# A change to a kernel

A Trainium2 kernel in Tile for eight cores. Each change is traced through the code before it is run; then its result is given, and at the end why.

## The inputs

From the reference program:

~~~python
kernel_name = 'mk_adj_preln_d4_adj_r2_de08dc'
~~~

The reference program's inputs, by name, type and shape, before any split over the cores:

~~~text
x: bfloat16 [8, 1024, 256]
adj: bfloat16 [1024, 1024]
L0_gnn_weight: bfloat16 [256, 256]
L0_gnn_bias: bfloat16 [256]
L1_gnn_weight: bfloat16 [256, 256]
L1_gnn_bias: bfloat16 [256]
L2_gnn_w_qkv: bfloat16 [256, 768]
L2_gnn_w_proj: bfloat16 [256, 256]
L2_gnn_b_proj: bfloat16 [256]
L2_gnn_ln_gamma: bfloat16 [256]
L2_gnn_ln_beta: bfloat16 [256]
L3_gnn_Wq: bfloat16 [256, 256]
L3_gnn_bq: bfloat16 [256]
L3_gnn_Wk: bfloat16 [256, 256]
L3_gnn_bk: bfloat16 [256]
L3_gnn_Wv: bfloat16 [256, 256]
L3_gnn_bv: bfloat16 [256]
L3_gnn_Wo: bfloat16 [256, 256]
L3_gnn_bo: bfloat16 [256]
~~~

## The kernel

This version passes the check below. Lines that stand in the diff are not repeated here, as marked.

~~~python
from concourse import mybir
import concourse.bass as bass
from concourse.masks import make_identity
F32 = mybir.dt.float32
BF = mybir.dt.bfloat16
AF = mybir.ActivationFunctionType
ALU = mybir.AluOpType
AX = mybir.AxisListType
NT = 8
H2 = 512
SCALE = 32.0 ** -0.5
LAG = 3
def input_shard_spec():
    return {"x": (("core_a", "core_b", "hbm"), None, None)}
def kernel(tc, ins, outs):
    nc = tc.nc
    with (
        tc.sbuf_pool(name="c", bufs=1) as c,
        tc.sbuf_pool(name="w", bufs=2) as w,
        tc.sbuf_pool(name="pp", bufs=3) as pp,
        tc.psum_pool(name="ps", bufs=3) as ps,
        tc.psum_pool(name="po", bufs=1) as po,
    ):
        nc.scalar.preload_act_table_set("natural_log_exp_and_others")
        def const(shape, dt, name, tag=None, bufs=1):
            return c.tile(shape, dt, name=name, tag=tag or name, bufs=bufs)
        x_bf = const([128, NT, 256], BF, "x_bf")
        nc.sync.dma_start(out=x_bf[:], in_=ins["x"][0].rearrange("(p t) d -> p t d", t=NT))
        adj = const([128, NT, 1024], BF, "adj", "A")
        adj_src = ins["adj"][:, :].rearrange("(p t) m -> p t m", t=NT)
        for t in range(NT):
            (nc.scalar if t % 2 == 0 else nc.sync).dma_start(out=adj[:, t, :], in_=adj_src[:, t, :])
        ident = const([128, 128], BF, "ident")
        make_identity(nc, ident[:])
        ones = const([128, 128], BF, "ones")
        nc.gpsimd.memset(ones[:], 1.0)
        zeros = const([128, 512], BF, "zeros")
        nc.vector.memset(zeros[:], 0.0)
        eps = const([128, 1], F32, "eps")
        nc.gpsimd.memset(eps[:], 1e-5)
        mhalf = const([128, 4], F32, "mhalf")
        nc.gpsimd.memset(mhalf[:], -0.5)
        def load_w(name, ncols):
            t_ = const([128, 2, ncols], BF, "W" + name)
            nc.sync.dma_start(out=t_[:], in_=ins[name][:, :].rearrange("(k p) o -> p k o", p=128))
            return t_
        def load_bc(name):
# ... lines 48 to 57 stand in the diff
            f_ = const([128, 2], F32, "F" + name)
# ... lines 59 to 70 stand in the diff
        Wk = load_w("L3_gnn_Wk", 256)
        Wv = load_w("L3_gnn_Wv", 256)
# ... lines 73 to 80 stand in the diff
            n = len(srcs)
            st = w.tile([128, n, 6], F32, name="st" + tag)
            mv = w.tile([128, n, 2], F32, name="mv" + tag)
            for i in range(n):
                nc.vector.bn_stats(st[:, i, :], srcs[i])
            for i in range(n):
                nc.vector.bn_aggr(mv[:, i, :], st[:, i, :])
            rs = w.tile([128, n], F32, name="rs" + tag)
            nc.scalar.activation(rs[:], mv[:, :, 1], AF.Ln, bias=eps[:])
            nc.scalar.activation(rs[:], rs[:], AF.Exp, scale=-0.5)
            if rowscale is not None:
                nc.vector.tensor_tensor(rs[:], rs[:], rowscale, op=ALU.mult)
            nb = w.tile([128, n], F32, name="nb" + tag)
            nc.vector.scalar_tensor_tensor(nb[:], mv[:, :, 0], -1.0, rs[:], op0=ALU.mult, op1=ALU.mult)
            return rs, nb
        def ln_stats(srcs, tag):
            n = len(srcs)
            st = w.tile([128, n, 6], F32, name="st" + tag)
            mv = w.tile([128, n, 2], F32, name="mv" + tag)
            for i in range(n):
                nc.vector.bn_stats(st[:, i, :], srcs[i])
            for i in range(n):
                nc.vector.bn_aggr(mv[:, i, :], st[:, i, :])
            rs = w.tile([128, n], F32, name="rs" + tag)
            nc.gpsimd.tensor_scalar(rs[:], mv[:, :, 1], 1e-5, None, op0=ALU.add)
            nc.gpsimd.tensor_tensor(rs[:], rs[:], mhalf[:, 0:n], op=ALU.pow)
            return mv, rs
        def ln_bias(mv, rs, tag):
            nb = w.tile([128, mv.shape[1]], F32, name="nb" + tag)
            nc.vector.scalar_tensor_tensor(nb[:], mv[:, :, 0], -1.0, rs[:], op0=ALU.mult, op1=ALU.mult)
            return nb
        def ln_relu(src, dst, hf, rowscale=None, steady=False):
            ts = range(hf * 4, hf * 4 + 4)
            rs, nb = ln_coeffs([src[:, t, :] for t in ts], "h", None if rowscale is None else rowscale[:, hf * 4 : hf * 4 + 4])
            for i, t in enumerate(ts):
                sc, bi = rs[:, i : i + 1], nb[:, i : i + 1]
                if steady:
                    eng = nc.gpsimd if i % 2 else nc.vector
                    eng.tensor_scalar(dst[:, t, :], src[:, t, :], sc, bi, op0=ALU.mult, op1=ALU.add)
                elif i % 2 == 0:
                    nc.scalar.activation(dst[:, t, :], src[:, t, :], AF.Relu, scale=sc, bias=bi)
                else:
                    nc.vector.tensor_scalar(dst[:, t, :], src[:, t, :], sc, bi, op0=ALU.mult, op1=ALU.add)
                    nc.vector.tensor_scalar(dst[:, t, :], dst[:, t, :], 0.0, None, op0=ALU.max)
        evac_i = [0]
        def evac(dst, src, both=True):
            evac_i[0] += 1
            if both and evac_i[0] % 2:
                nc.scalar.activation(dst, src, AF.Copy)
# ... lines 130 to 136 stand in the diff
        ET = const([128, NT, 1024], BF, "ET")
        x1 = const([128, NT, 256], F32, "x1", "xx", 2)
        x1b = x1
        h1 = const([128, NT, 256], BF, "h1", "hh", 2)
        x2 = const([128, NT, 256], F32, "x2", "xx", 2)
        x2b = x2
        rdeg = const([128, NT], F32, "rdeg")
        dpos = const([128, NT], F32, "dpos")
        def transpose_adj(t0):
            tp = psum(BF)
            for a in range(2):
                blk = adj[:, t0 + a, :].rearrange("p (q s) -> p s q", s=NT)
                for s in range(NT):
                    nc.tensor.transpose(tp[:, a, s * 128 : (s + 1) * 128], blk[:, s, :], ident[:])
            return tp
        def adj_evac(t0, tp):
            for a in range(2):
                t = t0 + a
                dst, src = adjT[:, :, t * 128 : (t + 1) * 128], tp[:, a, :].rearrange("p (s q) -> p s q", s=NT)
                if a == 0:
                    nc.scalar.activation(dst, src, AF.Copy)
                else:
                    nc.vector.tensor_copy(dst, src)
        def degree(t):
            junk = w.tile([128, 1024], BF, name="junk", tag="df")
            nc.scalar.activation(junk[:], adj[:, t, :], AF.Copy, accum_out=deg[:, t : t + 1])
        def row_max():
            n = 512
            src = adj
            while n >= 64:
                nc.vector.tensor_tensor(ET[:, :, 0:n], src[:, :, 0:n], src[:, :, n : 2 * n], op=ALU.max)
                src = ET
                n //= 2
            nc.vector.reduce_max(amx[:].unsqueeze(2), ET[:, :, 0:64], axis=AX.X)
        def mask_rows(t):
            nc.vector.tensor_scalar(maskT[:, t, :], adjT[:, t, :], 0.0, None, op0=ALU.not_equal)
        def e_diff(t):
            nc.vector.tensor_scalar(adj[:, t, :], adj[:, t, :], amx[:, t : t + 1], None, op0=ALU.subtract)
        def e_rows(t):
            tp = po.tile([128, 1024], BF, name="O" if t % 2 else "Z")
            blk = adj[:, t, :].rearrange("p (q s) -> p s q", s=NT)
            for s in range(NT):
                nc.tensor.transpose(tp[:, s * 128 : (s + 1) * 128], blk[:, s, :], ident[:])
            nc.scalar.activation(ET[:, :, t * 128 : (t + 1) * 128], tp[:].rearrange("p (s q) -> p s q", s=NT), AF.Exp, scale=1e9)
        def y_mm(yp, h, nh, ms, ds=(0, 1)):
            for d in ds:
                for m in ms:
                    nc.tensor.matmul(
                        yp[:, d, :], lhsT=h[:, m, d * 128 : (d + 1) * 128], rhs=adjT[:, m, nh * H2 : (nh + 1) * H2],
                        start=(m == 0), stop=(m == NT - 1),
                    )
        def y_evac(yp, act=False):
            yT = w.tile([128, 2, 512], BF, name="yT")
            if act:
                nc.scalar.activation(yT[:, 0, :], yp[:, 0, :], AF.Copy)
            else:
# ... lines 193 to 213 stand in the diff
                nc.vector.scalar_tensor_tensor(
                    x2[:, t, :], zp[:, i // 2, (i % 2) * 256 : (i % 2 + 1) * 256], rdeg[:, t : t + 1], x1b[:, t, :], op0=ALU.mult, op1=ALU.add
                )
        def ln1(hf):
# ... lines 218 to 275 stand in the diff
            tps.append(transpose_adj(2))
            ln_relu(x_bf, h0, 1)
            adj_evac(2, tps[1])
            for t in (4, 6):
                adj_evac(t, transpose_adj(t))
            for t in range(5):
                degree(t)
            yp0, yp1 = psum(), psum()
            y_mm(yp0, h0, 0, range(8))
            row_max()
            yT0 = y_evac(yp0)
# ... lines 287 to 293 stand in the diff
            nc.scalar.activation(rdeg[:], rdeg[:], AF.Exp, scale=-0.5)
            nc.vector.tensor_tensor(rdeg[:], rdeg[:], dpos[:], op=ALU.mult)
            for t in range(0, 4):
                e_diff(t)
            fin0(0, zp0)
# ... lines 299 to 305 stand in the diff
                y_mm(yps[nh], h1, nh, range(4))
            fin0(1, zp1)
            ln1(1)
            y_mm(yps[0], h1, 0, range(4, 8))
            y_mm(yps[1], h1, 1, range(4, 8))
            for t in range(4, NT):
                e_diff(t)
            e_rows(1)
# ... lines 314 to 526 stand in the diff
~~~

## The check

Each version is built for the chip and then run in the instruction-level simulator with its race detector on. The run must end, and the outputs must be finite and agree with the reference within bounds. A version can fail by a data race, a semaphore race, a deadlock, NaN or inf, wrong values, a read of memory that it has not written, or a refusal by the build. The simulator fills memory that was never written with NaN and refuses most reads of bytes that still belong to an earlier tile. Tile gives a tile its slot at its first write; tiles of one tag take their slots in the order in which the code first writes them, while other ready work may be reordered; a deadlock over slots is found when the kernel is built. The race detector takes semaphore waits and drains, with what follows from them, as order. Queue order serves between TensorE's matmuls and transposes, except in the row-tile case below; on another engine it does not order a compute instruction's write after an earlier compute instruction's read, whatever the distance. It also counts as data races, when nothing orders them, two engines on one PSUM bank and 32-partition quadrant, reads included; two matmuls from different row tiles of one tiling mode into one bank and quadrant; and two Pool instructions in which different Q7 cores both read or both write the same 16 partitions, the cores being counted from each operand's start partition. A wait on an engine's compute instruction covers its earlier compute instructions. Most reads of SBUF or PSUM bytes last written under another tensor's name are refused, padding included.

## Change 1, to the kernel above

~~~diff
--- before.py
+++ after.py
@@ -48,10 +48,6 @@
             t_ = const([128, 256], BF, "B" + name)
             nc.sync.dma_start(out=t_[:], in_=ins[name][:].unsqueeze(0).broadcast_to([128, 256]))
             return t_
-        def load_row(name):
-            t_ = const([1, 256], BF, "R" + name)
-            nc.sync.dma_start(out=t_[:], in_=ins[name][:].unsqueeze(0))
-            return t_
         def load_col(name):
             t_ = const([128, 2], BF, "C" + name)
             nc.sync.dma_start(out=t_[:], in_=ins[name][:].rearrange("(k p) -> p k", p=128))
@@ -59,12 +55,12 @@
             nc.gpsimd.tensor_copy(f_[:], t_[:])
             return f_
         W0 = load_w("L0_gnn_weight", 256)
-        b0 = load_row("L0_gnn_bias")
+        b0 = load_bc("L0_gnn_bias")
         W1 = load_w("L1_gnn_weight", 256)
         b1 = load_bc("L1_gnn_bias")
         Wqkv = load_w("L2_gnn_w_qkv", 768)
         Wp = load_w("L2_gnn_w_proj", 256)
-        bp = load_row("L2_gnn_b_proj")
+        bp = load_bc("L2_gnn_b_proj")
         gam = load_bc("L2_gnn_ln_gamma")
         bet = load_bc("L2_gnn_ln_beta")
         Wq = load_w("L3_gnn_Wq", 256)
@@ -73,8 +69,8 @@
         Wo = load_w("L3_gnn_Wo", 256)
         bq = load_col("L3_gnn_bq")
         bk = load_col("L3_gnn_bk")
-        bv = load_row("L3_gnn_bv")
-        bo = load_row("L3_gnn_bo")
+        bv = load_bc("L3_gnn_bv")
+        bo = load_bc("L3_gnn_bo")
         def psum(dt=F32):
             return ps.tile([128, 2, 512 if dt == F32 else 1024], dt, name="S", tag="S")
         def ln_coeffs(srcs, tag, rowscale=None):
@@ -130,7 +126,7 @@
             else:
                 nc.vector.tensor_copy(dst, src)
         h0 = const([128, NT, 256], BF, "h0", "hh", 2)
-        adjT = const([128, NT, 1024], BF, "adjT")
+        adjT = const([128, NT, 1024], BF, "adjT", "AT")
         deg = const([128, NT], F32, "deg")
         maskT = const([128, NT, 1024], BF, "maskT", "M")
         amx = const([128, NT], F32, "amx")
@@ -193,21 +189,18 @@
                 nc.vector.tensor_copy(yT[:, 0, :], yp[:, 0, :])
             nc.scalar.activation(yT[:, 1, :], yp[:, 1, :], AF.Copy)
             return yT
-        def gconv_z(yT, W, nh, brow):
+        def gconv_z(yT, W, nh):
             zp = psum()
             for i in range(4):
                 o_ = zp[:, i // 2, (i % 2) * 256 : (i % 2 + 1) * 256]
                 for d in range(2):
-                    nc.tensor.matmul(o_, lhsT=yT[:, d, i * 128 : (i + 1) * 128], rhs=W[:, d, :], start=(d == 0), stop=(d == 1 and brow is None))
-                if brow is not None:
-                    nc.tensor.matmul(o_, lhsT=ones[0:1, :], rhs=brow[0:1, :], start=False, stop=True)
+                    nc.tensor.matmul(o_, lhsT=yT[:, d, i * 128 : (i + 1) * 128], rhs=W[:, d, :], start=(d == 0), stop=(d == 1))
             return zp
         def fin0(nh, zp):
             for a in range(2):
                 t = nh * 4 + a * 2
-                nc.vector.tensor_tensor(
-                    x1[:, t : t + 2, :].rearrange("p t d -> p (t d)"), zp[:, a, :], x_bf[:, t : t + 2, :].rearrange("p t d -> p (t d)"), op=ALU.add
-                )
+                dst = x1[:, t : t + 2, :].rearrange("p t d -> p (t d)")
+                nc.vector.tensor_tensor(dst, zp[:, a, :], dst, op=ALU.add)
         def fin1(nh, zp):
             for i in range(4):
                 t = nh * 4 + i
@@ -218,58 +211,44 @@
             ln_relu(x1, h1, hf, rowscale=rdeg)
             for t in range(hf * 4, hf * 4 + 4):
                 nc.gpsimd.tensor_tensor(x1b[:, t, :], x1[:, t, :], b1[:], op=ALU.add)
-        def qkv(hbuf, T, t0, nt, wq, wk, wv, cols, bvrow, relu, both):
-            hT, QT, KT, V = T
-            n = nt * 128
-            ns = slice(t0 * 128, t0 * 128 + n)
-            def do_t():
-                tp = psum(BF)
-                for d in range(2):
-                    for i in range(nt):
-                        nc.tensor.transpose(tp[:, d, i * 128 : (i + 1) * 128], hbuf[:, t0 + i, d * 128 : (d + 1) * 128], ident[:])
-                for d in range(2):
-                    if relu:
-                        nc.vector.tensor_scalar(hT[:, d, ns], tp[:, d, 0:n], 0.0, None, op0=ALU.max)
-                    else:
-                        evac(hT[:, d, ns], tp[:, d, 0:n], both)
-            def do_qk(dst, wt, bi):
+        def qkv2_first():
+            hT, QT, KT, V = T2
+            tp = psum(BF)
+            for d in range(2):
+                for i in range(4):
+                    nc.tensor.transpose(tp[:, d, i * 128 : (i + 1) * 128], h2[:, i, d * 128 : (d + 1) * 128], ident[:])
+            for d in range(2):
+                evac(hT[:, d, 0:H2], tp[:, d, 0:512])
+            for dst, c0 in ((KT, 256), (QT, 0)):
                 qp = psum()
                 for g in range(2):
                     for d in range(2):
-                        nc.tensor.matmul(qp[:, g, 0:n], lhsT=wt(d)[:, g * 128 : (g + 1) * 128], rhs=hT[:, d, ns], start=(d == 0), stop=(d == 1))
+                        nc.tensor.matmul(
+                            qp[:, g, :], lhsT=Wqkv[:, d, c0 + g * 128 : c0 + (g + 1) * 128], rhs=hT[:, d, 0:H2], start=(d == 0), stop=(d == 1)
+                        )
                 for g in range(2):
-                    if cols is None:
-                        evac(dst[:, g, ns], qp[:, g, 0:n], both)
-                    else:
-                        nc.vector.tensor_scalar(dst[:, g, ns], qp[:, g, 0:n], cols[bi][:, g : g + 1], None, op0=ALU.add)
-            def do_v():
-                vp = psum()
-                for i in range(nt):
-                    t = t0 + i
-                    o_ = vp[:, i // 2, (i % 2) * 256 : (i % 2 + 1) * 256]
-                    for d in range(2):
-                        nc.tensor.matmul(o_, lhsT=hT[:, d, t * 128 : (t + 1) * 128], rhs=wv(d), start=(d == 0), stop=(d == 1 and bvrow is None))
-                    if bvrow is not None:
-                        nc.tensor.matmul(o_, lhsT=ones[0:1, :], rhs=bvrow[0:1, :], start=False, stop=True)
-                for a in range(nt // 2):
-                    evac(V[:, t0 + a * 2 : t0 + a * 2 + 2, :].rearrange("p t d -> p (t d)"), vp[:, a, :], both)
-            return [do_t, lambda: do_qk(KT, wk, 1), lambda: do_qk(QT, wq, 0), do_v]
-        def qkv_tiles(tag):
-            return (
-                const([128, 2, 1024], BF, "hT" + tag, "hT", 1), const([128, 2, 1024], BF, "QT" + tag, "QT", 2),
-                const([128, 2, 1024], BF, "KT" + tag, "KT", 2), const([128, NT, 256], BF, "V" + tag, "V", 2),
-            )
+                    evac(dst[:, g, 0:H2], qp[:, g, :])
+            vp = psum()
+            for i in range(4):
+                for d in range(2):
+                    nc.tensor.matmul(
+                        vp[:, i // 2, (i % 2) * 256 : (i % 2 + 1) * 256], lhsT=hT[:, d, i * 128 : (i + 1) * 128], rhs=Wqkv[:, d, 512:768],
+                        start=(d == 0), stop=(d == 1),
+                    )
+            for a in range(2):
+                evac(V[:, a * 2 : a * 2 + 2, :].rearrange("p t d -> p (t d)"), vp[:, a, :])
         h2 = const([128, NT, 256], BF, "h2", "hh", 2)
-        T2 = qkv_tiles("2")
-        side = []
-        unit_i = [0]
-        def qkv2(hf):
-            return qkv(h2, T2, hf * 4, 4, lambda d: Wqkv[:, d, 0:256], lambda d: Wqkv[:, d, 256:512], lambda d: Wqkv[:, d, 512:768], None, None, hf == 1, hf == 0)
+        T2 = (
+            const([128, 2, 1024], BF, "hT2", "hT"), const([128, 2, 1024], BF, "QT2"),
+            const([128, 2, 1024], BF, "KT2"), const([128, NT, 256], BF, "V2"),
+        )
         ET_ = mybir.EngineType
         with tc.manual_schedule(engines={ET_.PE, ET_.DVE, ET_.Activation}):
             warm = psum()
             for i in range(8):
                 nc.tensor.matmul(warm[:, i % 2, :], lhsT=ones[:], rhs=zeros[:], start=True, stop=True)
+            for t in range(NT):
+                nc.gpsimd.tensor_tensor(x1[:, t, :], x_bf[:, t, :], b0[:], op=ALU.add)
             tps = [transpose_adj(0)]
             ln_relu(x_bf, h0, 0)
             adj_evac(0, tps[0])
@@ -287,7 +266,7 @@
             y_mm(yp1, h0, 1, range(8), (0,))
             for t in range(5, 8):
                 degree(t)
-            zp0 = gconv_z(yT0, W0, 0, b0)
+            zp0 = gconv_z(yT0, W0, 0)
             nc.vector.tensor_scalar(dpos[:], deg[:], 0.0, None, op0=ALU.is_gt)
             nc.vector.tensor_scalar(rdeg[:], deg[:], 1e-18, None, op0=ALU.max)
             nc.scalar.activation(rdeg[:], rdeg[:], AF.Ln)
@@ -299,7 +278,7 @@
             y_mm(yp1, h0, 1, range(8), (1,))
             yT1 = y_evac(yp1, True)
             ln1(0)
-            zp1 = gconv_z(yT1, W0, 1, b0)
+            zp1 = gconv_z(yT1, W0, 1)
             e_rows(0)
             yps = [psum(), psum()]
             for nh in range(2):
@@ -314,213 +293,387 @@
             for t in range(NT):
                 mask_rows(t)
             yT0 = y_evac(yps[0])
-            zp0 = gconv_z(yT0, W1, 0, None)
+            zp0 = gconv_z(yT0, W1, 0)
             yT1 = y_evac(yps[1], True)
             fin1(0, zp0)
-            zp1 = gconv_z(yT1, W1, 1, None)
+            zp1 = gconv_z(yT1, W1, 1)
             ln_relu(x2, h2, 0)
             fin1(1, zp1)
             for t in range(2, NT):
                 e_rows(t)
-            fs = qkv2(0)
-            fs[0]()
-            fs[1]()
-            fs[2]()
-            fs[3]()
+            qkv2_first()
             mv, rs = ln_stats([x2[:, t, :] for t in range(4, 8)], "t4")
             nb = ln_bias(mv, rs, "t4")
             for i in range(4):
                 t = 4 + i
                 nc.vector.tensor_scalar(h2[:, t, :], x2[:, t, :], rs[:, i : i + 1], nb[:, i : i + 1], op0=ALU.mult, op1=ALU.add)
-        for i, f in enumerate(qkv2(1)):
-            side.append((7 + 2 * i, f))
-        for t in range(NT):
-            nc.gpsimd.tensor_tensor(x2b[:, t, :], x2[:, t, :], bet[:], op=ALU.add)
+        PE, ACT, DVE, POOL = "PE", "ACT", "DVE", "POOL"
+        class Slots:
+            def __init__(self, tiles):
+                self.free = [(0.0, i, t_) for i, t_ in enumerate(tiles)]
+            def when(self):
+                return min(self.free)[0] if self.free else None
+            def take(self):
+                it = min(self.free)
+                self.free.remove(it)
+                return it
+        class Hold:
+            def __init__(self, slots, readers):
+                self.slots, self.readers, self.until, self.item = slots, readers, 0.0, None
+            @property
+            def tile(self):
+                return self.item[2]
+        class Task:
+            def __init__(self, engs, fn, deps=(), prio=0, takes=(), gives=(), rule=None):
+                self.__dict__.update(locals())
+                self.end = None
+                self.eng = None
+                tasks.append(self)
+        tasks = []
+        clock = {PE: 0.0, ACT: 0.0, DVE: 0.0, POOL: 0.0}
+        handles = {PE: nc.tensor, ACT: nc.scalar, DVE: nc.vector, POOL: nc.gpsimd}
+        def start_time(k, e):
+            t_ = clock[e]
+            for d in k.deps:
+                if d.end is None:
+                    return None
+                t_ = max(t_, d.end + (0.2 if d.eng != e else 0.0 if e == PE else 0.12))
+            for h in k.takes:
+                w_ = h.slots.when()
+                if w_ is None:
+                    return None
+                t_ = max(t_, w_ + 0.2)
+            if k.rule is not None and not k.rule(k, e, t_):
+                return None
+            return t_
+        def run_schedule():
+            while tasks:
+                best = None
+                opts = {}
+                for k in tasks:
+                    for e, dur in k.engs:
+                        st = start_time(k, e)
+                        if st is not None:
+                            opts.setdefault(e, []).append((st, k, dur))
+                            if best is None or st < best[0]:
+                                best = (st, e)
+                st, e = best
+                _, _, i = min((k.prio, s_, i) for i, (s_, k, d) in enumerate(opts[e]) if s_ <= st + 0.1)
+                st, k, dur = opts[e][i]
+                for h in k.takes:
+                    h.item = h.slots.take()
+                k.end = st + dur
+                k.eng = e
+                clock[e] = k.end
+                k.fn(handles[e])
+                for h in k.gives:
+                    h.readers -= 1
+                    h.until = max(h.until, k.end)
+                    if h.readers == 0:
+                        h.slots.free.append((h.until, h.item[1], h.item[2]))
+                tasks.remove(k)
         x3 = const([128, NT, 256], F32, "x3", "xx", 2)
         h3 = const([128, NT, 256], BF, "h3", "hh", 2)
-        T3 = qkv_tiles("3")
-        def proj(OT, Wt, brow, nt):
-            op_ = psum()
-            for i in range(nt):
-                o_ = op_[:, i // 2, (i % 2) * 256 : (i % 2 + 1) * 256]
+        T3all = const([128, 8, 1024], BF, "T3all", "AT")
+        T3 = (
+            const([128, 2, 1024], BF, "hT3", "hT"), T3all[:, 0:2, :], T3all[:, 2:4, :],
+            T3all[:, 4:6, :].rearrange("p a (t d) -> p (a t) d", d=256),
+        )
+        NPM = 24
+        PSUM_S = Slots([psum() for _ in range(3)])
+        PMS = Slots([pp.tile([128, 2, 512], BF, name="PM%d" % i, tag="PM%d" % i, bufs=1) for i in range(NPM)])
+        O, Z = po.tile([128, 512], F32, name="O"), po.tile([128, 512], F32, name="Z")
+        def projections(h_src, dep, T, t0, wk, wq, wv, cols, bvt, relu, K, Q, Vd):
+            hT, QT, KT, V = T
+            ns = slice(t0 * 128, t0 * 128 + 256)
+            s1, s2, s3 = Hold(PSUM_S, 1), Hold(PSUM_S, 2), Hold(PSUM_S, 1)
+            def tr(_):
+                tp = s1.tile[:].bitcast(BF)
+                for d in range(2):
+                    for i in range(2):
+                        nc.tensor.transpose(tp[:, 0, (d * 2 + i) * 128 : (d * 2 + i + 1) * 128], h_src[:, t0 + i, d * 128 : (d + 1) * 128], ident[:])
+            def tr_ev(_):
+                src = s1.tile[:].bitcast(BF)[:, 0, 0:512].rearrange("p (d n) -> p d n", d=2)
+                if relu:
+                    nc.vector.tensor_scalar(hT[:, :, ns], src, 0.0, None, op0=ALU.max)
+                else:
+                    nc.vector.tensor_copy(hT[:, :, ns], src)
+            def kq(_):
+                for a, wt in enumerate((wk, wq)):
+                    for g in range(2):
+                        for d in range(2):
+                            nc.tensor.matmul(
+                                s2.tile[:, a, g * 256 : (g + 1) * 256], lhsT=wt(d)[:, g * 128 : (g + 1) * 128], rhs=hT[:, d, ns],
+                                start=(d == 0), stop=(d == 1),
+                            )
+            def kq_ev(a, dst):
+                def f(_):
+                    src = s2.tile[:, a, :].rearrange("p (g n) -> p g n", g=2)
+                    if cols is None:
+                        nc.vector.tensor_copy(dst[:, :, ns], src)
+                    else:
+                        nc.vector.tensor_tensor(dst[:, :, ns], src, cols[a][:].unsqueeze(2).broadcast_to([128, 2, 256]), op=ALU.add)
+                return f
+            def v(_):
+                for i in range(2):
+                    for d in range(2):
+                        nc.tensor.matmul(
+                            s3.tile[:, 0, i * 256 : (i + 1) * 256], lhsT=hT[:, d, (t0 + i) * 128 : (t0 + i + 1) * 128], rhs=wv(d),
+                            start=(d == 0), stop=(d == 1),
+                        )
+            def v_ev(_):
+                src = s3.tile[:, 0, :].rearrange("p (t d) -> p t d", t=2)
+                if bvt is None:
+                    nc.vector.tensor_copy(V[:, t0 : t0 + 2, :], src)
+                else:
+                    nc.vector.tensor_tensor(V[:, t0 : t0 + 2, :], src, bvt[:].unsqueeze(1).broadcast_to([128, 2, 256]), op=ALU.add)
+            k = Task([(PE, 0.4)], tr, [dep], 1000, [s1])
+            k = kt_ = Task([(DVE, 0.35)], tr_ev, [k], 1, gives=[s1])
+            k = Task([(PE, 1.1)], kq, [k], 1000, [s2])
+            ke = Task([(DVE, 0.6)], kq_ev(0, KT), [k], 1, gives=[s2])
+            qe = Task([(DVE, 0.6)], kq_ev(1, QT), [k], 1, gives=[s2])
+            k = Task([(PE, 0.6)], v, [kt_], 1001, [s3])
+            ve = Task([(DVE, 0.6)], v_ev, [k], 1, gives=[s3])
+            for t in (t0, t0 + 1):
+                K[t], Q[t], Vd[t] = ke, qe, ve
+        class Done:
+            def __init__(self, end, eng):
+                self.end, self.eng = end, eng
+        x2b_done = {}
+        for t in range(NT):
+            x2b_done[t] = Task([(POOL, 0.63)], lambda _, t=t: nc.gpsimd.tensor_tensor(x2b[:, t, :], x2[:, t, :], bet[:], op=ALU.add), [], 5)
+        K2, Q2, V2d = {}, {}, {}
+        for t in range(4):
+            K2[t] = Q2[t] = V2d[t] = Done(0.0, DVE)
+        for t0 in (4, 6):
+            projections(
+                h2, Done(2.5, DVE), T2, t0, lambda d: Wqkv[:, d, 256:512], lambda d: Wqkv[:, d, 0:256], lambda d: Wqkv[:, d, 512:768],
+                None, None, False, K2, Q2, V2d,
+            )
+        K3, Q3, V3d = {}, {}, {}
+        class Pass:
+            pass
+        order = []
+        sent = []
+        def pv_pass():
+            for p in order:
+                if p.pv_left:
+                    return p
+            return None
+        def make_passes(T, K, Q, Vd, mask, t0, nt, groups, tail):
+            hT, QT, KT, V = T
+            nq = nt * 128
+            q0 = t0 * 128
+            OT = []
+            ps2 = []
+            for g in range(2):
+                p = Pass()
+                p.pv_left = NT
+                p.cnt = 0
+                p.out = 0
+                p.pvs = []
+                ps2.append(p)
+                order.append(p)
+            prev = {ps2[0]: order[-3] if len(order) > 2 else None, ps2[1]: ps2[0]}
+            def add_step(p, g, kts):
+                nk = len(kts)
+                pms = [Hold(PMS, 1), Hold(PMS, 1)]
+                masks = []
+                for hp in range(2):
+                    sh = Hold(PSUM_S, 1)
+                    pm = pms[hp]
+                    def smm(_, hp=hp, sh=sh):
+                        p.out += 1
+                        for jj in range(2):
+                            j = hp * 2 + jj
+                            sl = slice(32 * j, 32 * j + 32)
+                            for ki, kt in enumerate(kts):
+                                nc.tensor.matmul(
+                                    sh.tile[:, jj, ki * nq : (ki + 1) * nq], lhsT=KT[sl, g, kt * 128 : (kt + 1) * 128],
+                                    rhs=QT[sl, g, q0 : q0 + nq], start=True, stop=True,
+                                )
+                    def ex(_, sh=sh, pm=pm):
+                        nc.scalar.activation(pm.tile[:], sh.tile[:], AF.Exp, scale=SCALE)
+                    def mk(eng, pm=pm):
+                        m_ = mask[:, kts[0] : kts[-1] + 1, q0 : q0 + nq].unsqueeze(1).broadcast_to([128, 2, nk, nq])
+                        v_ = pm.tile[:].rearrange("p a (k q) -> p a k q", k=nk)
+                        eng.tensor_tensor(v_, v_, m_, op=ALU.mult)
+                    def may(k_, e, t_):
+                        cur = pv_pass()
+                        return cur is p or sum(q_.out for q_ in order if q_ is not cur) < NPM - 12
+                    n_s[0] += 1
+                    a = Task([(PE, 0.33)], smm, [K[t] for t in kts] + [Q[t0 + i] for i in range(nt)], n_s[0], [sh, pm], rule=may)
+                    b = Task([(ACT, 0.904)], ex, [a], n_s[0], gives=[sh])
+                    c_ = Task([(DVE, 0.61), (POOL, 2.08)], mk, [b], 3000 + n_s[0], rule=mask_rule)
+                    c_.is_mask = True
+                    masks.append(c_)
+                def pv(_):
+                    for ki, kt in enumerate(kts):
+                        for dst, is_o in ((O, True), (Z, False)):
+                            for j in range(4):
+                                hh = g * 4 + j
+                                sl = slice(32 * j, 32 * j + 32)
+                                nc.tensor.matmul(
+                                    dst[sl, 0:nq], lhsT=V[:, kt, hh * 32 : hh * 32 + 32] if is_o else ones[:, 0:32],
+                                    rhs=pms[j // 2].tile[:, j % 2, ki * nq : (ki + 1) * nq],
+                                    start=(p.cnt == 0), stop=(p.cnt == NT - 1),
+                                )
+                        p.cnt += 1
+                    p.out -= 2
+                    p.pv_left -= nk
+                def turn(k_, e, t_):
+                    return pv_pass() is p
+                deps = masks + [Vd[t] for t in kts]
+                if prev[p] is not None:
+                    deps.append(prev[p].norm)
+                p.pvs.append(Task([(PE, 0.62)], pv, deps, 2000 + n_s[0], gives=pms, rule=turn))
+            def add_norm(p, g):
+                nb_ = nq // 32
+                big = nq / 512.0
+                st = {}
+                def n0(_):
+                    st["zt"] = w.tile([128, 512], F32, name="zt", bufs=1)
+                    nc.vector.transpose(st["zt"][:, 0:nq], Z[:, 0:nq])
+                def n1(_):
+                    st["rzs"] = w.tile([128, 16], F32, name="rzs")
+                    nc.vector.reciprocal(st["rzs"][:, 0:nb_], st["zt"][:, 0:nq].rearrange("p (b r) -> p b r", r=32)[:, :, 0])
+                def n2(_):
+                    st["rz"] = w.tile([128, 512], F32, name="rz", bufs=1)
+                    nc.vector.transpose(st["rz"][:, 0:nq], st["rzs"][:, 0:nb_].unsqueeze(2).broadcast_to([128, nb_, 32]))
+                def n3(_):
+                    if not OT:
+                        OT.append(w.tile([128, 2, 512], BF, name="OT"))
+                    nc.vector.tensor_tensor(OT[0][:, g, 0:nq], O[:, 0:nq], st["rz"][:, 0:nq], op=ALU.mult)
+                k = Task([(DVE, 0.06 + 0.54 * big)], n0, p.pvs, 0)
+                k = Task([(DVE, 0.17)], n1, [k], 0)
+                k = Task([(DVE, 0.06 + 0.54 * big)], n2, [k], 0)
+                p.norm = Task([(DVE, 0.06 + 0.54 * big)], n3, [k], 0)
+            for g in range(2):
+                add_norm(ps2[g], g)
+            for gr in groups:
                 for g in range(2):
-                    nc.tensor.matmul(o_, lhsT=OT[:, g, i * 128 : (i + 1) * 128], rhs=Wt[:, g, :], start=(g == 0), stop=False)
-                nc.tensor.matmul(o_, lhsT=ones[0:1, :], rhs=brow[0:1, :], start=False, stop=True)
-            return [op_]
-        ready = set()
-        def later(*steps):
-            u = unit_i[0]
-            for du, f in steps:
-                u += du
-                side.append((u, f))
-        def tail2(t0, nt, OT):
+                    for kts in gr:
+                        add_step(ps2[g], g, kts)
+            for i in range(0, nt, 2):
+                tail(t0 + i, OT, i, [ps2[0].norm, ps2[1].norm])
+        n_s = [0]
+        def mask_rule(k, e, t_):
+            if e == DVE:
+                return True
+            if sent:
+                return False
+            older = [m for m in tasks if getattr(m, "is_mask", False) and m.deps[0].end is not None and m.deps[0].end <= t_ and m.prio < k.prio]
+            return len(older) >= 1
+        def ln_tasks(src, mid, deps, tag):
             k = {}
-            tag = "t%d" % nt
-            def p0():
-                ops = proj(OT, Wp, bp, nt)
-                o = w.tile([128, 4, 256], BF, name="to", bufs=1)[:, 0:nt, :]
-                for a in range(nt // 2):
-                    nc.vector.tensor_copy(o[:, 2 * a : 2 * a + 2, :].rearrange("p t d -> p (t d)"), ops[0][:, a, :])
-                k["mv"], k["rs"] = ln_stats([o[:, i, :] for i in range(nt)], tag)
-                s1 = w.tile([128, 4, 256], F32, name="ts", bufs=1)[:, 0:nt, :]
-                for i in range(nt):
-                    nc.gpsimd.tensor_tensor(s1[:, i, :], o[:, i, :], x2b[:, t0 + i, :], op=ALU.add)
-                k["o"], k["s1"] = o, s1
-            def p1():
-                o, s1, rs = k["o"], k["s1"], k["rs"]
-                nb = ln_bias(k["mv"], rs, tag)
-                for i in range(nt):
-                    nc.vector.tensor_scalar(o[:, i, :], o[:, i, :], rs[:, i : i + 1], nb[:, i : i + 1], op0=ALU.mult, op1=ALU.add)
-                nc.vector.tensor_tensor(o, o, gam[:].unsqueeze(1).broadcast_to([128, nt, 256]), op=ALU.mult)
-                nc.vector.tensor_tensor(x3[:, t0 : t0 + nt, :], s1, o, op=ALU.add)
-                k["mv"], k["rs"] = ln_stats([x3[:, t0 + i, :] for i in range(nt)], tag)
-            def p2():
-                rs = k["rs"]
-                nb = ln_bias(k["mv"], rs, tag)
-                for i in range(nt):
-                    eng = nc.gpsimd if i % 2 else nc.vector
-                    eng.tensor_scalar(h3[:, t0 + i, :], x3[:, t0 + i, :], rs[:, i : i + 1], nb[:, i : i + 1], op0=ALU.mult, op1=ALU.add)
-            fs = qkv(h3, T3, t0, nt, lambda d: Wq[:, d, :], lambda d: Wk[:, d, :], lambda d: Wv[:, d, :], (bq, bk), bv, True, False)
-            later((2, p0), (nt // 2 + 2, p1), (nt // 2 + 2, p2), (2, fs[0]), (1, fs[1]), (1, fs[2]), (1, lambda: (fs[3](), ready.update(range(t0, t0 + nt)))))
-        everyB = []
-        def tail3(t0, nt, OT):
-            later((3, lambda: tail3_a(t0, nt, OT)))
-        def tail3_a(t0, nt, OT):
-            ops = proj(OT, Wo, bo, nt)
-            mine = w.tile([128, nt, 256], BF, name="mine%d" % nt)
-            for a in range(nt // 2):
-                nc.vector.tensor_tensor(mine[:, 2 * a : 2 * a + 2, :].rearrange("p t d -> p (t d)"), ops[0][:, a, :],
-                    x3[:, t0 + 2 * a : t0 + 2 * a + 2, :].rearrange("p t d -> p (t d)"), op=ALU.add)
-            if t0 == 0:
-                every = const([128, 8, nt * 256], BF, "everyA", "A")
-            else:
-                if t0 == 4:
-                    everyB.append(const([128, 2, 8, 512], BF, "everyB", "M"))
-                every = everyB[0][:, t0 // 2 - 2]
-            with tc.collective(replica_groups=[list(range(8))], shared_outs=[every[:]], sems=1) as cc:
-                (recv,) = cc.sems
-                cc.remote_dma_broadcast_einops(
-                    every[:], mine[:].rearrange("p a b -> p (a b)"), remote_sem=recv, repeat="R p f -> S p R f"
+            def stats(_):
+                st = w.tile([128, 2, 6], F32, name="st" + tag)
+                k["mv"] = w.tile([128, 2, 2], F32, name="mv" + tag)
+                for i in range(2):
+                    nc.vector.bn_stats(st[:, i, :], src(i))
+                for i in range(2):
+                    nc.vector.bn_aggr(k["mv"][:, i, :], st[:, i, :])
+            def rstd(_):
+                k["rs"] = w.tile([128, 2], F32, name="rs" + tag)
+                nc.gpsimd.tensor_scalar(k["rs"][:], k["mv"][:, :, 1], 1e-5, None, op0=ALU.add)
+                nc.gpsimd.tensor_tensor(k["rs"][:], k["rs"][:], mhalf[:, 0:2], op=ALU.pow)
+            def bias(_):
+                k["nb"] = w.tile([128, 2], F32, name="nb" + tag)
+                nc.vector.scalar_tensor_tensor(k["nb"][:], k["mv"][:, :, 0], -1.0, k["rs"][:], op0=ALU.mult, op1=ALU.mult)
+            a = Task([(DVE, 0.95)], stats, deps, 2)
+            b = Task([(POOL, 0.95)], rstd, [a], 0)
+            return Task([(DVE, 0.08)], bias, [b], 2), k
+        def proj(slot, OT, i, Wt):
+            for a in range(2):
+                for g in range(2):
+                    nc.tensor.matmul(
+                        slot.tile[:, 0, a * 256 : (a + 1) * 256], lhsT=OT[0][:, g, (i + a) * 128 : (i + a + 1) * 128], rhs=Wt[:, g, :],
+                        start=(g == 0), stop=(g == 1),
+                    )
+        def tail2(t0, OT, i, deps):
+            sl = Hold(PSUM_S, 1)
+            r = {}
+            def ev(_):
+                r["o"] = w.tile([128, 2, 256], BF, name="to")
+                nc.vector.tensor_tensor(
+                    r["o"][:], sl.tile[:, 0, :].rearrange("p (t d) -> p t d", t=2), bp[:].unsqueeze(1).broadcast_to([128, 2, 256]), op=ALU.add
                 )
-                cc.wait_inc(recv, 16, acquire=[every[:]])
-            dst = outs[0][:, :, :].rearrange("r (p t) d -> p r t d", t=NT)
-            for r in range(8):
-                (nc.sync if r % 2 else nc.scalar).dma_start(
-                    out=dst[:, r, t0 : t0 + nt, :].rearrange("p t d -> p (t d)"), in_=every[:, r, :],
+            def s1(_):
+                r["s"] = w.tile([128, 2, 256], F32, name="ts")
+                nc.gpsimd.tensor_tensor(r["s"][:], r["o"][:], x2b[:, t0 : t0 + 2, :], op=ALU.add)
+            def norm(_):
+                for a in range(2):
+                    nc.vector.tensor_scalar(
+                        r["u"][:, a, :], r["o"][:, a, :], k1["rs"][:, a : a + 1], k1["nb"][:, a : a + 1], op0=ALU.mult, op1=ALU.add
+                    )
+            def norm_(_):
+                r["u"] = w.tile([128, 2, 256], BF, name="tu")
+                norm(_)
+            def gamma(_):
+                nc.vector.tensor_tensor(r["u"][:], r["u"][:], gam[:].unsqueeze(1).broadcast_to([128, 2, 256]), op=ALU.mult)
+            def addx(_):
+                nc.vector.tensor_tensor(x3[:, t0 : t0 + 2, :], r["s"][:], r["u"][:], op=ALU.add)
+            def h3n(_):
+                for a in range(2):
+                    nc.vector.tensor_scalar(
+                        h3[:, t0 + a, :], x3[:, t0 + a, :], k2["rs"][:, a : a + 1], k2["nb"][:, a : a + 1], op0=ALU.mult, op1=ALU.add
+                    )
+            def addbo(_):
+                nc.gpsimd.tensor_tensor(x3[:, t0 : t0 + 2, :], x3[:, t0 : t0 + 2, :], bo[:].unsqueeze(1).broadcast_to([128, 2, 256]), op=ALU.add)
+            a = Task([(PE, 0.55)], lambda _: proj(sl, OT, i, Wp), deps, 1000, [sl])
+            e = Task([(DVE, 0.6)], ev, [a], 1, gives=[sl])
+            t1, k1 = ln_tasks(lambda j: r["o"][:, j, :], None, [e], "a")
+            ts = Task([(POOL, 1.2)], s1, [e, x2b_done[t0], x2b_done[t0 + 1]], 1)
+            a = Task([(DVE, 0.52)], norm_, [t1], 2)
+            a = Task([(DVE, 0.36)], gamma, [a], 2)
+            a = Task([(DVE, 0.6)], addx, [a, ts], 2)
+            t2, k2 = ln_tasks(lambda j: x3[:, t0 + j, :], None, [a], "b")
+            hk = Task([(DVE, 0.65)], h3n, [t2], 2)
+            bo_done[t0] = Task([(POOL, 1.2)], addbo, [hk], 5)
+            projections(h3, hk, T3, t0, lambda d: Wk[:, d, :], lambda d: Wq[:, d, :], lambda d: Wv[:, d, :], (bk, bq), bv, True, K3, Q3, V3d)
+        bo_done = {}
+        mines = {}
+        every_b = []
+        def tail3(t0, OT, i, deps):
+            sl = Hold(PSUM_S, 1)
+            c0, nt = (0, 4) if t0 < 4 else (t0, 2)
+            def ev(_):
+                if c0 not in mines:
+                    mines[c0] = w.tile([128, nt, 256], BF, name="mine%d" % nt)
+                nc.vector.tensor_tensor(
+                    mines[c0][:, t0 - c0 : t0 - c0 + 2, :], sl.tile[:, 0, :].rearrange("p (t d) -> p t d", t=2), x3[:, t0 : t0 + 2, :], op=ALU.add
                 )
-        class Pass:
-            def __init__(self, T, mask, tail, t0, nt, g, shared):
-                self.__dict__.update(locals())
-                self.cnt = 0
-                self.O = None
-        backlog = []
-        def emit_exp(ps_, kts, hp):
-            hT, QT, KT, V = ps_.T
-            q0, nq = ps_.t0 * 128, ps_.nt * 128
-            g = ps_.g
-            S = psum()
-            for jj in range(2):
-                j = hp * 2 + jj
-                sl = slice(32 * j, 32 * j + 32)
-                for ki, kt in enumerate(kts):
-                    nc.tensor.matmul(
-                        S[:, jj, ki * nq : (ki + 1) * nq], lhsT=KT[sl, g, kt * 128 : (kt + 1) * 128], rhs=QT[sl, g, q0 : q0 + nq],
-                        start=True, stop=True,
+            def send(_):
+                sent.append(t0)
+                mine = mines[c0]
+                if c0 == 0:
+                    every = const([128, 8, nt * 256], BF, "everyA", "A")
+                else:
+                    if c0 == 4:
+                        every_b.append(const([128, 2, 8, 512], BF, "everyB", "M"))
+                    every = every_b[0][:, c0 // 2 - 2]
+                with tc.collective(replica_groups=[list(range(8))], shared_outs=[every[:]], sems=1) as cc:
+                    (recv,) = cc.sems
+                    cc.remote_dma_broadcast_einops(
+                        every[:], mine[:].rearrange("p a b -> p (a b)"), remote_sem=recv, repeat="R p f -> S p R f"
                     )
-            PM = pp.tile([128, 2, 512], BF, name="PM", bufs=20)
-            nc.scalar.activation(PM[:], S[:], AF.Exp, scale=SCALE)
-            eng = nc.gpsimd if unit_i[0] % 4 == 2 else nc.vector
-            nk = len(kts)
-            mk = ps_.mask[:, kts[0] : kts[-1] + 1, q0 : q0 + nq].unsqueeze(1).broadcast_to([128, 2, nk, nq])
-            pm = PM[:].rearrange("p a (k q) -> p a k q", k=nk)
-            eng.tensor_tensor(pm, pm, mk, op=ALU.mult)
-            return PM
-        def emit_pv(ps_, kts, PMs):
-            hT, QT, KT, V = ps_.T
-            nq = ps_.nt * 128
-            if ps_.O is None:
-                ps_.O = po.tile([128, 512], F32, name="O")
-                ps_.Z = po.tile([128, 512], F32, name="Z")
-            for ki, kt in enumerate(kts):
-                for dst, is_o in ((ps_.O, True), (ps_.Z, False)):
-                    for j in range(4):
-                        hh = ps_.g * 4 + j
-                        sl = slice(32 * j, 32 * j + 32)
-                        nc.tensor.matmul(
-                            dst[sl, 0:nq], lhsT=V[:, kt, hh * 32 : hh * 32 + 32] if is_o else ones[:, 0:32],
-                            rhs=PMs[j // 2][:, j % 2, ki * nq : (ki + 1) * nq],
-                            start=(ps_.cnt == 0), stop=(ps_.cnt == NT - 1),
-                        )
-                ps_.cnt += 1
-            if ps_.cnt == NT:
-                nb_ = nq // 32
-                zt = w.tile([128, 512], F32, name="zt", bufs=1)
-                rzs = w.tile([128, 16], F32, name="rzs")
-                rz = w.tile([128, 512], F32, name="rz", bufs=1)
-                nc.vector.transpose(zt[:, 0:nq], ps_.Z[:, 0:nq])
-                nc.vector.reciprocal(rzs[:, 0:nb_], zt[:, 0:nq].rearrange("p (b r) -> p b r", r=32)[:, :, 0])
-                nc.vector.transpose(rz[:, 0:nq], rzs[:, 0:nb_].unsqueeze(2).broadcast_to([128, nb_, 32]))
-                OT = ps_.shared
-                nc.vector.tensor_tensor(OT[:, ps_.g, 0:nq], ps_.O[:, 0:nq], rz[:, 0:nq], op=ALU.mult)
-                if ps_.g == 1:
-                    ps_.tail(ps_.t0, ps_.nt, OT)
-        def mk_pair(T, mask, tail, t0, nt):
-            OT = w.tile([128, 2, 512], BF, name="OT")
-            return [Pass(T, mask, tail, t0, nt, g, OT) for g in range(2)]
-        units = []
-        def add(ps_, kt_groups):
-            for kts in kt_groups:
-                units.append((ps_, kts))
+                    cc.wait_inc(recv, 16, acquire=[every[:]])
+                dst = outs[0][:, :, :].rearrange("r (p t) d -> p r t d", t=NT)
+                for r_ in range(8):
+                    (nc.scalar if c0 == 6 and r_ % 2 else nc.sync).dma_start(
+                        out=dst[:, r_, c0 : c0 + nt, :].rearrange("p t d -> p (t d)"), in_=every[:, r_, :],
+                    )
+            a = Task([(PE, 0.55)], lambda _: proj(sl, OT, i, Wo), deps, 1000, [sl])
+            e = Task([(DVE, 0.6)], ev, [a, bo_done[t0]], 1, gives=[sl])
+            if t0 + 2 == c0 + nt:
+                Task([(POOL, 1.0)], send, [e], 4)
         full = [[k] for k in range(8)]
         pairs = [[k, k + 1] for k in range(0, 8, 2)]
-        a0, a1 = mk_pair(T2, maskT, tail2, 0, 4)
-        add(a0, full[:4]); add(a1, full[:4]); add(a0, full[4:]); add(a1, full[4:])
+        make_passes(T2, K2, Q2, V2d, maskT, 0, 4, [full[:4], full[4:]], tail2)
         for t0 in (4, 6):
-            a0, a1 = mk_pair(T2, maskT, tail2, t0, 2)
-            add(a0, pairs); add(a1, pairs)
-        a0, a1 = mk_pair(T3, ET, tail3, 0, 4)
-        for ks in (full[:4], full[4:6], full[6:]):
-            add(a0, ks); add(a1, ks)
+            make_passes(T2, K2, Q2, V2d, maskT, t0, 2, [pairs], tail2)
+        make_passes(T3, K3, Q3, V3d, ET, 0, 4, [full[:4], full[4:6], full[6:]], tail3)
         for t0 in (4, 6):
-            a0, a1 = mk_pair(T3, ET, tail3, t0, 2)
-            add(a0, pairs); add(a1, pairs)
-        active = [None]
-        step_i = [0]
-        hold = [0]
-        def drain(limit, most):
-            for _ in range(most):
-                sel = None
-                for i, (ps_, kts, PMs, st) in enumerate(backlog):
-                    if active[0] is ps_ or (active[0] is None and step_i[0] >= hold[0]):
-                        sel = i
-                        break
-                if sel is None or backlog[sel][3] > step_i[0] - limit:
-                    return False
-                ps_, kts, PMs, st = backlog.pop(sel)
-                active[0] = ps_
-                emit_pv(ps_, kts, PMs)
-                if ps_.cnt == NT:
-                    active[0] = None
-                    hold[0] = step_i[0] + 2
-            return True
-        def run_side(upto):
-            while side and min(s_[0] for s_ in side) <= upto:
-                i = min(range(len(side)), key=lambda k: side[k][0])
-                side.pop(i)[1]()
+            make_passes(T3, K3, Q3, V3d, ET, t0, 2, [pairs], tail3)
         with tc.manual_schedule(engines={ET_.PE, ET_.DVE, ET_.Activation, ET_.Pool}):
-            for ps_, kts in units:
-                PMs = []
-                for hp in range(2):
-                    run_side(unit_i[0])
-                    while ps_.T is T3 and not ready.issuperset(kts):
-                        run_side(min(s_[0] for s_ in side))
-                    PMs.append(emit_exp(ps_, kts, hp))
-                    unit_i[0] += 1
-                backlog.append((ps_, kts, PMs, step_i[0]))
-                drain(3, 2)
-                step_i[0] += 1
-            while backlog:
-                hold[0] = 0
-                step_i[0] += 8
-                drain(0, 1)
-            run_side(1 << 30)
+            run_schedule()
~~~

### Trace

1. The diff, hunk by hunk.
 - `load_row` goes. b0, bp, bv and bo become `load_bc` tiles [128,256] BF.
 - `adjT` gets tag "AT".
 - `gconv_z` loses its bias matmul. `fin0` adds zp onto x1 in place, and x1 is prefilled by Pool with x_bf + b0.
 - `qkv` is replaced by `qkv2_first` (token tiles 0..3). T2 tiles get their own tags, with hT in tag "hT".
 - The unit list becomes a list scheduler (`Slots`, `Hold`, `Task`, `run_schedule`). It has three persistent "S" PSUM tiles, 24 "PM%d" tiles, one O and one Z.
 - `T3all` takes tag "AT" and holds QT, KT and V for layer 3.
 - `projections`, `make_passes`, `ln_tasks`, `tail2` and `tail3` are tasks with priorities. Tags "to", "ts", "tu" and "OT" of pool w have 2 buffers.

2. Biases. `nc.gpsimd.tensor_tensor(x1[:, t, :], x_bf[:, t, :], b0[:], op=ALU.add)` writes all 8 tiles of x1 under its own name before `fin0` adds zp. One input there is PSUM and one is SBUF, which is legal for VectorE. `stop=(d == 1)` now closes the group. bp and bv are added during evacuation, and bo to x3 only after `h3n` has read x3. The values match the old ones.

3. Space. PM grows from 20 to 24 tiles of 2 KiB (+8 KiB). QT, KT and V lose one 4 KiB buffer each (-12 KiB). "tu" adds 2 KiB, "to" and "ts" keep their totals, and a [1,256] row cost the same bytes as a broadcast row. The net is about -2 KiB. PSUM has 3×2 banks plus O and Z, which is 8.

4. Views. `T3all[:, 4:6, :]` as (a t) d gives 8 tiles of 256, contiguous. `tr` fills columns 0..511 of the bitcast tile and `tr_ev` reads exactly those. K is a=0 with `bk`, Q is a=1 with `bq`. Each exp reads 2×512 columns: nk·nq is 1·512 or 2·256, all written by `smm`.

5. Row tiles. `smm` writes row tile j=2hp+jj to bank jj. Within one S tile the two row tiles use different banks. A later `smm` into the slot follows the exp that read it, so a semaphore lies between. The Trainium skill's PSUM page makes that collision a matter of bank and quadrant, and none occurs here.

6. O and Z across passes. `turn` and `prev[p].norm` keep one pass at a time. cnt runs 0..7, with start at 0 and stop at 7. The prior pass's `n3` reads O before the next PV writes it, so each next PV truly waits for `n3`.

7. Slots in emission order. Is a tile of a tag ever first written before the last reader of the tile two back has been emitted? For OT: OT#0 belongs to pass pair t0=0, OT#1 to t0=4, OT#2 to t0=6. OT#0's readers are `proj` for t0=0 and t0=2, PE tasks of priority 1000. OT#2's first write is `n3` of pair 6, g=0, on DVE. The engines are in manual order, so emission order matters.

8. Who wins the PE? `smm` has priority n_s (1..128) and `proj` has 1000. Both take an S slot, so when an exp frees one both have the same start time, and `min((k.prio, s_, i)...)` picks `smm` while any is ready. Layer 2 has 32+16+16 = 64 `smm` tasks. Layer 3's need K3 and Q3, which come only through `tail2`, hence through `proj`. So `proj(0)` gets a slot only when `smm` is held back by `may` or used up.

9. Does `may` hold it back? It blocks a non-current pass only when the other passes' `out` reaches 12. Per two-PM step, ACT costs 1.81, PE about 1.28 and DVE 1.22, so PV keeps up. Early on there is a stall: 16 `smm` run, then K2[4..7] must be projected. That ends before pair 0 finishes, hence before `proj(0)` exists. By this estimate the limit is likely not met once `proj(0)` exists. PMs do not limit either, since 24 exist.

10. Timing of pair 6, with E_i the end of exp i and spacing 0.904. Pair 6 g=0 holds exps 49..56, and g=1 holds 57..64. An S slot freed by exp i serves `smm` i+3, so slots from exps up to 61 go to `smm`. `proj(0)` starts at E62+0.2 = E56+5.62, and `proj(2)` at E56+6.53.
 For g=0: mask 56 ends at E56+0.81 and the last PV at 1.63. n0 runs 1.83–2.16, then mask 58 slips in until 2.77. n1 ends at 2.94, then mask 59 runs until 3.55. n2 ends at 3.88, then mask 60 runs until 4.49. n3 runs 4.49–4.82. So `n3` writes OT#2 before `proj(0)` is emitted, by about 1.1.
 The first PV of g=1 starts at 5.02 and also precedes `proj(0)` on PE.

11. The cycle. `n3` on DVE waits for OT#0's slot, which is released after both `proj` tasks on PE. Those stand behind the g=1 PV in PE's manual order. That PV waits for `n3`, because it overwrites O. The Python clock models PSUM and PM slots through `takes`, but the w tags such as "OT" have no `Hold`, so the scheduler cannot see this wait. A slip under about 1.5 leaves the cycle, since `proj(2)` is later still.

12. Remaining places. "to" and "tu" have the same unmodelled two buffers, but their writers come after `proj`. hT3 follows all hT2 reads through V2d, PV and norm. T3all follows `mask_rows`. everyA and everyB follow the last uses of adj and maskT. Pool operands all lie in SBUF and start at partition 0.

13. Weighing. Data, ranges and bank use close. The riskiest point is the OT tag with two buffers, under a scheduler that starves `proj` by priority. The estimated clock puts OT#2's first write ahead of OT#0's readers, which would be a slot deadlock found at build. The margin is about a microsecond of modelled time over a hand-run schedule, so some doubt remains. Forecast: deadlock.

Verdict before the run: it deadlocks (chance of passing: 36 in 100).

### Result

The version deadlocked.

~~~text
concourse.bass_interp.DeadlockException: Deadlock detected!
Tile to_1482 (needed by I-1483, InstTensorTensor from kernel.py::598) is waiting for a slot of tag 'to' (without tag= or offset=, a tile's tag is its name) of pool 'w' (bufs=2); all of that tag's slots are held by to_1468, to_1478.
If the tiles on a line above must be live at the same time, raise bufs= for their tag or give some of them another tag.
Core 0, ins I-1504, InstBNStats from kernel.py::573 deadlocked waiting for instruction I-1483, InstTensorTensor from kernel.py::598 to start in instruction I-1504
Core 0, ins I-1505, InstBNStats from kernel.py::573 deadlocked waiting for instruction I-1504, InstBNStats from kernel.py::573 to start in instruction I-1505
Core 0, ins I-1506, InstBNStatsAggregate from kernel.py::575 deadlocked waiting for instruction I-1504, InstBNStats from kernel.py::573 to complete in instruction I-1506
Core 0, ins I-1506, InstBNStatsAggregate from kernel.py::575 deadlocked waiting for instruction I-1505, InstBNStats from kernel.py::573 to start in instruction I-1506
Core 0, ins I-1507, InstBNStatsAggregate from kernel.py::575 deadlocked waiting for instruction I-1506, InstBNStatsAggregate from kernel.py::575 to start in instruction I-1507
Core 0, ins I-1525, InstTensorTensor from kernel.py::603 deadlocked waiting for instruction I-1483, InstTensorTensor from kernel.py::598 to complete in instruction I-1525
Core 0, ins I-1544, InstBNStats from kernel.py::573 deadlocked waiting for instruction I-1504, InstBNStats from kernel.py::573 to start in instruction I-1544
Core 0, ins I-1544, InstBNStats from kernel.py::573 deadlocked waiting for instruction I-1507, InstBNStatsAggregate from kernel.py::575 to start in instruction I-1544
Core 0, ins I-1545, InstBNStats from kernel.py::57
~~~

## Trying a fix

Tile to_1482, first written by I-1483 (line 598), wants a slot of `to` while to_1468 and to_1478 hold both; the message is cut, but I-1504 and I-1544 already queue behind I-1483. In `tail2`, `ev` has priority 1 and `norm_`, the last DVE reader of `r["o"]`, priority 2 behind a Pool `rstd`. `smm` outranks `proj`, so the projections bunch, likely three `ev` go out first, and the third waits for a `norm_` queued behind it. The new `tail2` tasks, whose `w` tiles no `Hold` models, set this off. If `to` keeps its two buffers, a repair can emit the first tail's readers before the third tail writes. An edge from its `h3n` to the third `proj` covers `to`, `ts`, `tu` and the statistics tiles without more SBUF. `OT` has the same slip in both layers; three buffers cover it.

~~~diff
--- before.py
+++ after.py
@@ -543,5 +543,5 @@
                 def n3(_):
                     if not OT:
-                        OT.append(w.tile([128, 2, 512], BF, name="OT"))
+                        OT.append(w.tile([128, 2, 512], BF, name="OT", bufs=3))
                     nc.vector.tensor_tensor(OT[0][:, g, 0:nq], O[:, 0:nq], st["rz"][:, 0:nq], op=ALU.mult)
                 k = Task([(DVE, 0.06 + 0.54 * big)], n0, p.pvs, 0)
@@ -621,5 +621,5 @@
             def addbo(_):
                 nc.gpsimd.tensor_tensor(x3[:, t0 : t0 + 2, :], x3[:, t0 : t0 + 2, :], bo[:].unsqueeze(1).broadcast_to([128, 2, 256]), op=ALU.add)
-            a = Task([(PE, 0.55)], lambda _: proj(sl, OT, i, Wp), deps, 1000, [sl])
+            a = Task([(PE, 0.55)], lambda _: proj(sl, OT, i, Wp), deps + tail_ends[-2:-1], 1000, [sl])
             e = Task([(DVE, 0.6)], ev, [a], 1, gives=[sl])
             t1, k1 = ln_tasks(lambda j: r["o"][:, j, :], None, [e], "a")
@@ -630,7 +630,9 @@
             t2, k2 = ln_tasks(lambda j: x3[:, t0 + j, :], None, [a], "b")
             hk = Task([(DVE, 0.65)], h3n, [t2], 2)
+            tail_ends.append(hk)
             bo_done[t0] = Task([(POOL, 1.2)], addbo, [hk], 5)
             projections(h3, hk, T3, t0, lambda d: Wk[:, d, :], lambda d: Wq[:, d, :], lambda d: Wv[:, d, :], (bk, bq), bv, True, K3, Q3, V3d)
         bo_done = {}
+        tail_ends = []
         mines = {}
         every_b = []
@@ -640,5 +642,5 @@
             def ev(_):
                 if c0 not in mines:
-                    mines[c0] = w.tile([128, nt, 256], BF, name="mine%d" % nt)
+                    mines[c0] = w.tile([128, nt, 256], BF, name="mine%d" % nt, bufs=4 // nt)
                 nc.vector.tensor_tensor(
                     mines[c0][:, t0 - c0 : t0 - c0 + 2, :], sl.tile[:, 0, :].rearrange("p (t d) -> p t d", t=2), x3[:, t0 : t0 + 2, :], op=ALU.add
~~~

A third tail cannot be emitted before the first tail's `h3n`, so two buffers serve all its tags. The edge sits on `proj`, before an S slot is taken, and `h3n` needs no S slot, so the list scheduler cannot stall. A fourth OT tile comes only after all layer 2 projections. OT grows by 2 KiB and `mine4`, used once, gives 2 KiB back. The remaining risk is a race or wrong value hidden by the build failure; passing seems likelier. Chance of passing: 76 in 100.

The patched version gave wrong values.

~~~text
AssertionError: relative error 1.865903e-01 > 2e-2
assert 0.18659033496885236 < 0.02
~~~

### A second try, on top of the first

The build now completes, so the slot deadlock is gone and a value fault that it hid shows. The relative error is 1.865903e-01 against 2e-2. Layer 2 takes ReLU of the normalised x2. For tiles 0..3 `ln_relu(x2, h2, 0)` applies it. For tiles 4..7 the first block ends with `nc.vector.tensor_scalar(h2[:, t, :], ...)`, only the multiply and add, and leaves ReLU to the evacuation of the transpose. The old `qkv2(hf)` passed `hf == 1` as `relu`, so `do_t` used `ALU.max` there. The new layer 2 call of `projections` passes `None, None, False`, so `tr_ev` copies negative values into hT2 and spoils K, Q and V of tiles 4..7. The call must pass True, as layer 3 does; the maximum after the transpose equals the one before.

~~~diff
--- before.py
+++ after.py
@@ -449,5 +449,5 @@
             projections(
                 h2, Done(2.5, DVE), T2, t0, lambda d: Wqkv[:, d, 256:512], lambda d: Wqkv[:, d, 0:256], lambda d: Wqkv[:, d, 512:768],
-                None, None, False, K2, Q2, V2d,
+                None, None, True, K2, Q2, V2d,
             )
         K3, Q3, V3d = {}, {}, {}
~~~

With `relu` True, `tr_ev` writes `max(x, 0)` for tiles 4..7, as the removed code did, while `cols` and `bvt` stay None, so no bias appears. It is one VectorE instruction in place of another with the same operands, and layer 3 already uses that form. Slots, task order and space are unchanged. What remains is a second wrong value or a race that the comparison hid, and none is apparent in the printed bias, mask and projection lines. Chance of passing: 90 in 100.

The patched version passed the check.

The runs confirm both repairs together: the deadlock and the wrong values are gone, though not on a chip. They do not prove `bufs=3` for `OT` or `bufs=4 // nt`, tested only with the edge; that `OT` "has the same slip" stays unshown. The patch cures the faults. An edge at `ev` instead of `proj` would do for these tags, so the patch orders the third projection more strictly than they need.

## Why change 1 failed

Two rules decide the case. From the code and the message: `takes` models PSUM and PM slots but no slots of `w`, so in a manual order a first write stays behind the reader that frees its slot only where the tasks' `deps`, rules, priorities and modelled times happen to put it there. Before the change, `later` set `p1` a counted `nt // 2 + 2` units after its `p0`, so a pair's readers of `o` were placed before the next pair's `p0`, and each pair made one `to` tile.

The second fault is one of values, from the code and the second run: where the normalisation leaves ReLU to a later step, every replacement of that step has to take it over. The flag `hf == 1` in `qkv2` had carried it for the second half. `qkv2_first` rightly dropped it for the first half, but `projections` serves the second.

On a chip. The build stops while the instructions are being ordered, so no program exists and nothing reaches a chip.

The trace in hindsight. The forecast was right, but by a wrong cause: steps 7 to 11 blame `OT`. Steps 8 and 11 found the mechanism, starved `proj` and `w` slots that no `Hold` models, on the wrong tag.

Step 12 closes `to` with "but their writers come after `proj`". That order protects nothing, since the reader that matters is `norm_`, about 2.62 modelled µs after `ev`, and a third `ev` overtakes it. Step 13's "The riskiest point is the OT tag" is false: it was `to`.

Step 11's cycle keeps both `proj` tasks of OT#0 from running, yet two `to` slots were held, so two projections had likely been ordered ahead. The OT timing of step 10 was a hand estimate and is not borne out by the message. The patched version gives `OT` three buffers, so it does not test that timing.

Step 13's "Data, ranges and bank use close" is false for data. Steps 1 and 4 follow `qkv` into its replacements without checking the `relu` argument, and the second run showed the values wrong.

To carry over. When a hand-written list scheduler fixes engine order, check every rotating tag it does not model: count how many first writes of that tag can be emitted before the readers of the oldest tile, using the priorities and the latency of the chain between. If every tile that holds one of the tag's slots has a reader that stands behind the waiting write, the cycle closes, whether in the order of the same engine or through a chain of waits over other engines. When a helper is rewritten, compare every flag that each old call passed with what the new call passes.
